# A change to a kernel

A Trainium2 kernel in Tile for eight cores. Each change is traced through the code before it is run; then its result is given, and at the end why.

## The inputs

From the reference program:

~~~python
kernel_name = 'mk_adj_preln_d2_adj_r2_1d5219'
_drawn_inputs = setup_float32
def setup_float32(seed: int=0):
    np.random.seed(seed)
    _w = jnp.asarray
    def _rec_inputs():
        import jax
        import jax.numpy as jnp
        _gk = jax.random.key(0)
        x = -0.0002928 + 1 * jax.random.normal(jax.random.fold_in(_gk, 1), (2048, 256), jnp.float32)
        _a = jax.random.bernoulli(jax.random.fold_in(_gk, 2), 0.0078125, (2048, 2048))
        _a = jnp.logical_or(_a, jnp.swapaxes(_a, -1, -2))
        _a = jnp.logical_or(_a, jnp.eye(2048, dtype=bool))
        _af = _a.astype(jnp.float32)
        _af = _af * jax.random.uniform(jax.random.fold_in(_gk, 3), (2048, 2048), jnp.float32, 0.05, 1000000000.0)
        adj = _af
        return (x, adj)
    x, adj = _rec_inputs()
    def _L0_gnn_setup():
        import jax, jax.numpy as jnp
        import numpy as np
        N_HEADS = 4
        N_HIDDEN = 256
        SLOPE = 0.01
        NEG = -1000000000.0
        key = jax.random.key(0)
        k1, k2, k3, k4 = jax.random.split(key, 4)
        N, F_IN = (4096, 256)
        h = jax.random.normal(k1, (N, F_IN), dtype=jnp.float32)
        W = jax.random.normal(k2, (F_IN, N_HIDDEN * N_HEADS), dtype=jnp.float32) * 0.05
        a = jax.random.normal(k3, (N_HEADS, 2 * N_HIDDEN, 1), dtype=jnp.float32) * 0.05
        adj_mat = jnp.where(jax.random.uniform(k4, (N, N)) < 0.01, 0.0, NEG).astype(jnp.float32)
        return {'h': h, 'adj_mat': adj_mat, 'W': W, 'a': a}
    _L0_gnn_all = _L0_gnn_setup()
    _L0_gnn_in = {k: v for k, v in _L0_gnn_all.items() if k in ('W', 'a')}
    del _L0_gnn_all
    def _L1_gnn_setup():
        import jax, jax.numpy as jnp
        import numpy as np
        N = 4096
        F_IN = 256
        F_OUT = 256
        DENSITY = 0.01
        key = jax.random.key(0)
        k_x, k_adj, k_w, k_b = jax.random.split(key, 4)
        input_features = jax.random.normal(k_x, (N, F_IN), dtype=jnp.float32)
        adj = (jax.random.uniform(k_adj, (N, N)) < DENSITY).astype(jnp.float32)
        idx = jnp.arange(N)
        adj = adj.at[idx, idx].set(1.0)
        W = jax.random.normal(k_w, (F_IN, F_OUT), dtype=jnp.float32) / np.sqrt(F_IN)
        b = jax.random.normal(k_b, (F_OUT,), dtype=jnp.float32) * 0.01
        return {'input_features': input_features, 'adj': adj, 'W': W, 'b': b}
    _L1_gnn_all = _L1_gnn_setup()
    _L1_gnn_in = {k: v for k, v in _L1_gnn_all.items() if k in ('W', 'b')}
    del _L1_gnn_all
    return {'x': x, 'adj': adj, 'L0_gnn_W': _L0_gnn_in['W'], 'L0_gnn_a': _L0_gnn_in['a'], 'L1_gnn_W': _L1_gnn_in['W'], 'L1_gnn_b': _L1_gnn_in['b']}
def setup_float32(seed=0):
    import zlib
    import numpy as np
    out = dict(_drawn_inputs(seed))
    spreads = {}
    factors = {'L1_gnn_b': 6.897}
    for name, (base, spread) in spreads.items():
        noise = np.random.default_rng([zlib.crc32(name.encode()), seed]).standard_normal(out[name].shape)
        drawn = base * np.exp(spread * noise) if base else spread * noise
        out[name] = jnp.asarray(drawn.astype(out[name].dtype))
    for name, factor in factors.items():
        out[name] = (out[name] * factor).astype(out[name].dtype)
    return out
def setup_inputs():
    return {k: jnp.asarray(v).astype(jnp.bfloat16) for k, v in setup_float32(0).items()}
~~~

## The kernel

This version passes the check below.

~~~python
import concourse.bass as bass
import concourse.tile as tile
from concourse import mybir
from concourse.libnrt import PhysicalAddress
from concourse.replica_groups import get_dma_mask_from_physical, logical_to_physical_core_id
BF = mybir.dt.bfloat16
F16 = mybir.dt.float16
F32 = mybir.dt.float32
I32 = mybir.dt.int32
ALU = mybir.AluOpType
ACT = mybir.ActivationFunctionType
AX = mybir.AxisListType
GROUPS = [list(range(8))]
N = 2048
F = 256
H = 4
NT = 16
FO = F + 1
VSQ_SAFE = (60.0 / 16.2) ** 2
PROD = (
    "uB0 uA0 uB1 pA0 uA1 uB2 pA1 uB3 uB4 pC0 uA2 pA2 uB5 pC1 uA3 uB6 pA3 pC2 uB7 uA4 pA4".split()
)
CONS = "B0 A0 B1 A1 B2 C0 B3 A2 B4 C1 B5 A3 C2 B6 A4 B7".split()
def input_shard_spec():
    core = ("core_a", "core_b", "hbm")
    return {"x": (core, None), "adj": (core, None)}
def rank_route(arm, src_rank, dst_rank):
    base = arm.logical - arm.logical % 8
    node = arm.node_id_4
    src = PhysicalAddress.from_phys(logical_to_physical_core_id(base + src_rank, node))
    dst = PhysicalAddress.from_phys(logical_to_physical_core_id(base + dst_rank, node))
    return dst.pnc, dst.rid, get_dma_mask_from_physical(src.phys, dst.phys)
def kernel(tc, ins, outs):
    nc = tc.nc
    x, adj, W, a = ins["x"], ins["adj"], ins["L0_gnn_W"], ins["L0_gnn_a"]
    W1, b1 = ins["L1_gnn_W"], ins["L1_gnn_b"]
    out = outs[0]
    with tc.sbuf_pool(name="sb", bufs=1) as sb, tc.psum_pool(name="ps", bufs=1) as ps, tc.sbuf_pool(
        name="wk", bufs=4
    ) as wk:
        def bank(shape, dt=F32, nm="pw"):
            return ps.tile(shape, dt, tag="b", bufs=8, name=nm)
        xt = sb.tile([128, 2, F], BF, name="xt")
        nc.sync.dma_start(out=xt[:], in_=x[:, :].rearrange("(p t) f -> p t f", t=2))
        a16 = sb.tile([16, 128], BF, name="a16")
        nc.sync.dma_start(out=a16[:], in_=a[:, :, :].flatten().rearrange("(r p) -> r p", p=128))
        Wt = sb.tile([128, 2, H * F], BF, name="Wt")
        for ft in range(2):
            nc.sync.dma_start(out=Wt[:, ft, :], in_=W[ft * 128 : (ft + 1) * 128, :])
        adjall = sb.tile([128, 2, N], BF, name="adjall")
        adjt = [[adjall[:, t, c * 1024 : (c + 1) * 1024] for c in range(2)] for t in range(2)]
        adjr = adj[:, :].rearrange("(p t) j -> p t j", t=2)
        for t in range(2):
            for c in range(2):
                nc.sync.dma_start(out=adjt[t][c], in_=adjr[:, t, c * 1024 : (c + 1) * 1024])
        W1t = sb.tile([128, 2, F], BF, name="W1t")
        nc.sync.dma_start(out=W1t[:], in_=W1[:, :].rearrange("(t p) f -> p t f", p=128))
        b1t = sb.tile([128, F], BF, name="b1t")
        nc.sync.dma_start(out=b1t[:], in_=b1[:].unsqueeze(0).to_broadcast([128, F]))
        def adj_block(src, t, jt):
            r = jt // 2
            s = (r % 4) * 256 + jt % 2
            return src[t][r // 4][:, s : s + 255 : 2]
        nc.scalar.preload_act_table_set("natural_log_exp_and_others")
        identt = sb.tile([128, 128], BF, name="identt")
        nc.gpsimd.memset(identt[:], 0.0)
        nc.gpsimd.affine_select(
            out=identt[:], in_=identt[:], compare_op=ALU.not_equal, fill=1.0,
            base=0, pattern=[[-1, 128]], channel_multiplier=1,
        )
        ident = identt[:]
        ones = sb.tile([128, 256], BF, name="ones")
        nc.vector.memset(ones[:], 1.0)
        hone = ones[:, 0:1]
        epst = sb.tile([128, 1], F32, name="epst")
        nc.vector.memset(epst[:], 1e-5)
        mine = sb.tile([128, 2, FO], BF, name="mine")
        nc.vector.memset(mine[:, :, F:FO], float(H))
        every2 = [sb.tile([128, 8, F], BF, name=f"res{t}") for t in range(2)]
        for t in range(2):
            nc.gpsimd.memset(every2[t][:], 0.0)
        def warmup(n):
            w_ = bank([128, 256], nm="warm")
            for _ in range(n):
                nc.tensor.matmul(w_[:], lhsT=ones[:, 0:128], rhs=ones[:], start=True, stop=True)
        def ln_a(s, nm):
            st = wk.tile([128, 6], F32, tag="bnst", name="bnst")
            nc.vector.bn_stats(st[:], s)
            mv = sb.tile([128, 2], F32, name=nm + "mv")
            nc.vector.bn_aggr(mv[:], st[:])
            return mv
        def ln_b(mv, nm):
            lnv = wk.tile([128, 1], F32, tag="lnv", name="lnv")
            nc.scalar.activation(lnv[:], mv[:, 1:2], ACT.Ln, bias=epst[:])
            rstd = sb.tile([128, 1], F32, name=nm + "rstd")
            nc.scalar.activation(rstd[:], lnv[:], ACT.Exp, scale=-0.5)
            return rstd
        def ln_relu_dve(d, s, mv, rstd):
            z = wk.tile([128, F], BF, tag="lnz", name="lnz")
            nc.vector.tensor_scalar(z[:], s, mv[:, 0:1], rstd[:], op0=ALU.subtract, op1=ALU.mult)
            nc.vector.tensor_scalar(d, z[:], 0.0, None, op0=ALU.max)
        def ln_nmr(mv, rstd, nm):
            nmr = sb.tile([128, 1], F32, name=nm + "nmr")
            nc.vector.scalar_tensor_tensor(
                nmr[:], in0=mv[:, 0:1], scalar=-1.0, in1=rstd[:], op0=ALU.mult, op1=ALU.mult
            )
            return nmr
        def ln_relu_act(d, s, rstd, nmr):
            nc.scalar.activation(d, s, ACT.Relu, bias=nmr[:], scale=rstd[:])
        amx = {}
        def amax_half(t, c):
            m = wk.tile([128, 512], BF, tag=f"mx{c}", name="mx")
            nc.vector.tensor_tensor(m[:], adjt[t][c][:, 0:512], adjt[t][c][:, 512:1024], op=ALU.max)
            amx[t, c] = m
        diag = sb.tile([128, 2, 128], BF, name="diag")
        def amax_comb(t):
            m = amx[t, 0]
            nc.vector.tensor_tensor(m[:], m[:], amx[t, 1][:], op=ALU.max)
        def amax_fold(t, w_):
            m = amx[t, 0]
            nc.vector.tensor_tensor(m[:, 0:w_], m[:, 0:w_], m[:, w_ : 2 * w_], op=ALU.max)
        am = sb.tile([128, 2], F32, name="am")
        def amax_max(t, w_):
            nc.vector.tensor_reduce(
                am[:, t : t + 1], amx[t, 0][:, 0:w_], axis=AX.X, op=ALU.max, negate=True
            )
        def amax_diag(t):
            nc.vector.tensor_scalar(diag[:, t, :], ident, am[:, t : t + 1], None, op0=ALU.mult)
        def true_max_attention(sl):
            ds = bass.ds
            one = lambda nm, shape, dt=BF: sb.tile(shape, dt, name="tm_" + nm)
            Vs = one("Vs", [128, H, 8])
            v32 = V32[:].rearrange("p t h s -> p h s t")
            vview = Vs[:].rearrange("p h (l s t) -> p h l s t", l=2, s=2)
            nc.vector.tensor_copy(vview[:, :, 0], v32)
            nc.vector.tensor_tensor(vview[:, :, 1], v32, vview[:, :, 0], op=ALU.subtract)
            zero = one("zero", [128, 128])
            nc.vector.memset(zero[:], 0.0)
            hTa = one("hTa", [128, 2, 16, 128])
            hr = one("hr", [128, F])
            hTt = one("hTt", [128, 2, 128])
            at = one("at", [128, 16, 128])
            vh = one("vh", [128, 8])
            si = one("si", [128, 1], F32)
            hq = one("hq", [128, 2, 128])
            z = one("z", [128, 16, 128], F32)
            mx = one("mx", [128, 1], F32)
            zs = one("zs", [128, 1], F32)
            E = one("E", [128, 16, 128])
            Er = one("Er", [128, 128])
            ET = one("ET", [128, 128])
            o = one("o", [128, F])
            oT = one("oT", [128, 2, 128])
            wc = one("wc", [128, 2, F])
            xa = one("xa", [128, 2, F], F32)
            nc.vector.tensor_copy(xa[:], xt[:])
            hall = every[:].rearrange("p r (t f) -> p (r t) f", t=2)
            adjv = adjall[:].rearrange("i t (r p u) -> i t r u p", r=8, u=2)
            zf = z[:].rearrange("i q p -> i (q p)")
            def init(k):
                nc.tensor.matmul(sl[k], lhsT=zero[:], rhs=zero[:], start=True, stop=False)
            def close(k):
                nc.tensor.matmul(sl[k], lhsT=zero[:], rhs=zero[:], start=False, stop=True)
            def turn(k, src):
                nc.tensor.matmul(sl[k], lhsT=src, rhs=ident, start=True, stop=True)
            with tc.For_i(0, NT, 1) as q:
                nc.vector.tensor_copy(hr[:], hall[:, ds(q, 1), 0:F].rearrange("p o f -> p (o f)"))
                for ft in range(2):
                    turn(ft, hr[:, ft * 128 : (ft + 1) * 128])
                    nc.vector.tensor_copy(hTa[:, ft, ds(q, 1), :].rearrange("f o p -> f (o p)"), sl[ft])
            with tc.For_i(0, 2, 1) as t:
                nc.vector.tensor_copy(hTt[:], hT[:, :, ds(t * 128, 128)])
                nc.vector.tensor_copy(
                    at[:].rearrange("i (r u) p -> i r u p", u=2),
                    adjv[:, ds(t, 1)].rearrange("i o r u p -> i (o r) u p"),
                )
                with tc.For_i(0, H, 1) as h:
                    nc.vector.tensor_copy(vh[:], Vs[:, ds(h, 1), :].rearrange("p o f -> p (o f)"))
                    nc.vector.tensor_copy(wc[:], Wt[:, :, ds(h * F, F)])
                    for k in range(4):
                        c = k // 2 * 4 + k % 2
                        nc.tensor.matmul(
                            sl[0][:, 0:1], lhsT=hTt[:, k % 2, :], rhs=vh[:, c : c + 1], start=k == 0, stop=k == 3
                        )
                    nc.vector.tensor_copy(si[:], sl[0][:, 0:1])
                    with tc.For_i(0, NT, 1) as q:
                        nc.vector.tensor_copy(hq[:], hTa[:, :, ds(q, 1), :].rearrange("f k o p -> f k (o p)"))
                        for k in range(4):
                            c = k // 2 * 4 + 2 + k % 2
                            nc.tensor.matmul(
                                sl[0], lhsT=vh[:, c : c + 1].to_broadcast([128, 128]), rhs=hq[:, k % 2],
                                start=k == 0, stop=k == 3,
                            )
                        nc.vector.tensor_scalar(
                            z[:, ds(q, 1), :].rearrange("i o p -> i (o p)"), sl[0], si[:], None, op0=ALU.add
                        )
                    nc.vector.scalar_tensor_tensor(zf, in0=zf, scalar=0.01, in1=zf, op0=ALU.mult, op1=ALU.max)
                    nc.vector.tensor_tensor(z[:], z[:], at[:], op=ALU.add)
                    nc.vector.tensor_reduce(mx[:], zf, axis=AX.X, op=ALU.max, negate=True)
                    nc.scalar.activation(E[:].rearrange("i q p -> i (q p)"), zf, ACT.Exp, bias=mx[:], accum_out=zs[:])
                    nc.vector.tensor_scalar(zs[:], zs[:], float(H), None, op0=ALU.mult)
                    nc.vector.reciprocal(zs[:], zs[:])
                    init(1)
                    init(2)
                    with tc.For_i(0, NT, 1) as q:
                        nc.vector.tensor_copy(Er[:], E[:, ds(q, 1), :].rearrange("i o p -> i (o p)"))
                        nc.vector.tensor_copy(hr[:], hall[:, ds(q, 1), 0:F].rearrange("p o f -> p (o f)"))
                        turn(0, Er[:])
                        nc.vector.tensor_copy(ET[:], sl[0])
                        for k in range(2):
                            nc.tensor.matmul(
                                sl[1 + k], lhsT=ET[:], rhs=hr[:, k * 128 : (k + 1) * 128], start=False, stop=False
                            )
                    for k in range(2):
                        close(1 + k)
                        nc.vector.tensor_scalar(o[:, k * 128 : (k + 1) * 128], sl[1 + k], zs[:], None, op0=ALU.mult)
                    for k in range(2):
                        turn(3 * k, o[:, k * 128 : (k + 1) * 128])
                        nc.vector.tensor_copy(oT[:, k], sl[3 * k])
                    for c in range(2):
                        cs = slice(c * 128, (c + 1) * 128)
                        for k in range(2):
                            nc.tensor.matmul(sl[1 + c], lhsT=oT[:, k], rhs=wc[:, k, cs], start=k == 0, stop=k == 1)
                        acc_ = xa[:, ds(t, 1), cs].rearrange("i o f -> i (o f)")
                        nc.vector.tensor_tensor(acc_, acc_, sl[1 + c], op=ALU.add)
            nc.vector.tensor_copy(xt[:], xa[:])
            nc.vector.memset(Wt[:], 0.0)
        sched = tc.manual_schedule(
            engines={
                mybir.EngineType.PE, mybir.EngineType.Activation, mybir.EngineType.DVE, mybir.EngineType.Pool
            }
        )
        sched.__enter__()
        warmup(14)
        mv0 = ln_a(xt[:, 0, :], "l00")
        rs0 = ln_b(mv0, "l00")
        mv1 = ln_a(xt[:, 1, :], "l01")
        rs1 = ln_b(mv1, "l01")
        aT = sb.tile([128, 16], BF, name="aT")
        pa = bank([128, 16], BF)
        nc.tensor.transpose(pa[:], a16[:], ident[0:16, 0:16])
        nc.vector.tensor_copy(aT[:], pa[:])
        aTv = aT[:].rearrange("p (h s t) -> p h t s", h=H, s=2, t=2)
        z0 = [wk.tile([128, F], BF, tag="lnz", name="lnz") for t in range(2)]
        for t, (mv, rs) in enumerate(((mv0, rs0), (mv1, rs1))):
            nc.vector.tensor_scalar(z0[t][:], xt[:, t, :], mv[:, 0:1], rs[:], op0=ALU.subtract, op1=ALU.mult)
        for t in range(2):
            nc.vector.tensor_scalar(mine[:, t, 0:F], z0[t][:], 0.0, None, op0=ALU.max)
        WT = [sb.tile([128, 8, 128], BF, name=f"WT{ft}") for ft in range(2)]
        hT = sb.tile([128, 2, F], BF, name="hT")
        pT = bank([128, 2, F], BF)
        for ft in range(2):
            for half in range(2):
                p = bank([128, 4, 128], BF)
                for c in range(4):
                    lo = (half * 4 + c) * 128
                    nc.tensor.transpose(p[:, c, :], Wt[:, ft, lo : lo + 128], ident)
                nc.scalar.copy(WT[ft][:, half * 4 : half * 4 + 4, :], p[:])
        for t in range(2):
            for ft in range(2):
                nc.tensor.transpose(pT[:, ft, t * 128 : (t + 1) * 128], mine[:, t, ft * 128 : (ft + 1) * 128], ident)
        GT = sb.tile([128, NT, 2, 128], BF, name="GT")
        pG = {}
        def g_trans(t, q):
            p = bank([128, 4, 128], nm="pG")
            pG[t, q] = p
            for k in range(4):
                nc.tensor.matmul(
                    p[:, k, :], lhsT=adj_block(adjt, t, q * 4 + k), rhs=ident, start=k == 0, stop=False
                )
        def g_exp(t, q):
            p = pG[t, q]
            nc.tensor.matmul(
                p[:], lhsT=ones[:, 0:128], rhs=diag[:, t : t + 1, :].to_broadcast([128, 4, 128]),
                start=False, stop=True,
            )
            nc.scalar.activation(GT[:, q * 4 : q * 4 + 4, t, :], p[:], ACT.Exp)
        pv = bank([128, 2, 2 * H])
        def vmm(ft):
            for h in range(H):
                for dt in range(2):
                    nc.tensor.matmul(
                        pv[:, ft, h * 2 : h * 2 + 2], lhsT=WT[ft][:, h * 2 + dt, :], rhs=aTv[:, h, dt, :],
                        start=dt == 0, stop=dt == 1,
                    )
        amax_half(0, 0)
        nc.scalar.copy(hT[:], pT[:])
        g_trans(0, 0)
        g_trans(0, 1)
        vmm(0)
        warmup(2)
        vmm(1)
        amax_half(0, 1)
        V = sb.tile([128, 2, H, 2], BF, name="V")
        nc.scalar.copy(V[:].rearrange("p t h s -> p t (h s)"), pv[:])
        amax_comb(0)
        ssq = sb.tile([128, 1], BF, name="ssq")
        vsq = wk.tile([128, 16], F32, tag="vsq", name="vsq")
        with nc.allow_low_precision(reason="compared with a bound that has slack"):
            nc.scalar.activation(vsq[:], pv[:].rearrange("p t c -> p (t c)"), ACT.Square, accum_out=ssq[:])
        V32 = sb.tile([128, 2, H, 2], F32, name="V32")
        nc.scalar.copy(V32[:].rearrange("p t h s -> p t (h s)"), pv[:])
        gate = sb.tile([128, 2], F32, name="gate")
        flag = sb.tile([1, 1], I32, name="flag")
        pd = bank([128, 2, H])
        for t in range(2):
            for ft in range(2):
                nc.tensor.matmul(
                    pd[:, t, :], lhsT=hT[:, ft, t * 128 : (t + 1) * 128], rhs=V[:, ft, :, 1],
                    start=ft == 0, stop=ft == 1,
                )
        pq = bank([128, 1])
        nc.tensor.matmul(pq[:], lhsT=ones[:, 0:128], rhs=ssq[:], start=True, stop=True)
        amax_half(1, 0)
        amax_fold(0, 256)
        dmine = sb.tile([128, 2, H], F32, name="dmine")
        nc.vector.tensor_scalar(gate[:, 0:1], pq[:], VSQ_SAFE, None, op0=ALU.is_le)
        nc.vector.tensor_scalar(gate[:, 1:2], pq[:], VSQ_SAFE, -0.99, op0=ALU.is_le, op1=ALU.mult)
        nc.scalar.copy(dmine[:], pd[:])
        dall = sb.tile([128, 8, 8], F32, name="dall")
        every = sb.tile([128, 8, 2 * FO], BF, name="every")
        with tc.collective(
            replica_groups=GROUPS, shared_outs=[dall[:], every[:]], sems=2, stream="gh"
        ) as cc:
            incs = [
                cc.remote_dma_broadcast_einops(o_, i_, remote_sem=cc.sems[k], repeat="R p f -> S p R f")
                for k, (o_, i_) in enumerate((
                    (dall[:], dmine[:].rearrange("p t h -> p (t h)")),
                    (every[:], mine[:].rearrange("p t f -> p (t f)")),
                ))
            ]
            cc.wait_inc(cc.sems[0], incs[0], acquire=[dall[:]])
            cc.wait_inc(cc.sems[1], incs[1], acquire=[every[:]])
        C = sb.tile([128, H, F], BF, name="C")
        S99 = sb.tile([128, H, F], F32, name="S99")
        pS = []
        for hp in range(2):
            p = bank([128, 2, F])
            pS.append(p)
            for h2 in range(2):
                for ft in range(2):
                    h = hp * 2 + h2
                    nc.tensor.matmul(
                        p[:, h2, :], lhsT=V[:, ft, h, 0:1].to_broadcast([128, 128]), rhs=hT[:, ft, :],
                        start=ft == 0, stop=ft == 1,
                    )
        g_trans(0, 2)
        g_trans(0, 3)
        g_trans(1, 0)
        g_trans(1, 1)
        amax_fold(0, 128)
        amax_half(1, 1)
        amax_max(0, 128)
        amax_comb(1)
        amax_diag(0)
        amax_fold(1, 256)
        amax_fold(1, 128)
        amax_max(1, 128)
        amax_diag(1)
        v = sb.tile([128, NT, H], F32, name="v")
        w = sb.tile([128, NT, H], F32, name="w")
        nd = sb.tile([128, NT, H], F32, name="nd")
        dv = dall[:].rearrange("p r (t h) -> p (r t) h", t=2)
        nc.gpsimd.tensor_scalar(flag[:], gate[0:1, 0:1], 0.5, None, op0=ALU.is_lt)
        dg = sb.tile([128, NT, H], F32, name="dg")
        nc.gpsimd.tensor_scalar(dg[:], dv, gate[:, 0:1], 1.0, op0=ALU.mult, op1=ALU.mult)
        nc.gpsimd.tensor_scalar(nd[:], dv, gate[:, 1:2], 1.0, op0=ALU.mult, op1=ALU.mult)
        for hp in range(2):
            nc.scalar.activation(C[:, hp * 2 : hp * 2 + 2, :], pS[hp][:], ACT.Exp, scale=gate[:, 1:2])
            if hp == 0:
                nc.scalar.activation(v[:], dg[:], ACT.Exp)
                nc.scalar.activation(w[:], dg[:], ACT.Exp, scale=0.01)
        g_exp(0, 0)
        g_exp(0, 1)
        g_exp(1, 0)
        g_exp(1, 1)
        for q in (2, 3):
            g_trans(1, q)
            g_exp(0, q)
            g_exp(1, q)
        nc.scalar.activation(S99[:], C[:], ACT.Ln)
        jt_of = {name: i for i, name in enumerate(CONS)}
        Us, Ps = {}, {}
        def u_dve(n):
            jt = jt_of[n]
            U = wk.tile([128, H, F], BF, tag="U", bufs=5, name="U")
            for h in range(H):
                nc.vector.tensor_scalar(
                    U[:, h, :], C[:, h, :], w[:, jt, h : h + 1], v[:, jt, h : h + 1], op0=ALU.mult, op1=ALU.max
                )
            Us[n] = U
        def u_act(n):
            jt = jt_of[n]
            U = wk.tile([128, H, F], BF, tag="UA", bufs=3, name="UA")
            for h in range(H):
                nc.scalar.activation(U[:, h, :], S99[:, h, :], ACT.Relu, bias=nd[:, jt, h : h + 1])
            for h in range(H):
                nc.scalar.activation(U[:, h, :], U[:, h, :], ACT.Exp, bias=dg[:, jt, h : h + 1])
            Us[n] = U
        def product(n, eng):
            jt = jt_of[n]
            P = wk.tile([128, H, F], BF, tag="P", bufs=8, name="P")
            g = GT[:, jt : jt + 1].rearrange("p k t i -> p k (t i)")
            eng.tensor_tensor(P[:], Us[n][:], g.to_broadcast([128, H, F]), op=ALU.mult)
            Ps[n] = P
        for n in CONS:
            if n[0] == "C":
                u_act(n)
        for op in PROD:
            n = op[1:]
            if op[0] == "u":
                u_dve(n)
            else:
                product(n, nc.vector)
            if n[0] == "B":
                product(n, nc.gpsimd)
        O = [[bank([128, 512], nm="O") for h in range(H)] for t in range(2)]
        def attend(n, t):
            jt = jt_of[n]
            hj = every[:, jt // 2, (jt % 2) * FO : (jt % 2 + 1) * FO]
            for h in range(H):
                nc.tensor.matmul(
                    O[t][h][:, 0:FO], lhsT=Ps[n][:, h, t * 128 : (t + 1) * 128], rhs=hj,
                    start=jt == 0, stop=jt == NT - 1,
                )
        for n in CONS[:-3]:
            for t in range(2):
                attend(n, t)
        for n in CONS[-3:]:
            attend(n, 0)
        for n in CONS[-3:]:
            attend(n, 1)
        A = [[sb.tile([128, N // 2], BF, name=f"A{t}{c}") for c in range(2)] for t in range(2)]
        def mask(t, c):
            nc.vector.tensor_scalar(A[t][c][:], adjt[t][c], 0.0, None, op0=ALU.not_equal)
        for t, c in ((0, 0), (0, 1), (1, 0)):
            mask(t, c)
        acc = sb.tile([128, 2, N // 2], BF, name="acc")
        def row_acc(t):
            nc.gpsimd.tensor_tensor(acc[:, t], A[t][0][:], A[t][1][:], op=ALU.add)
        row_acc(0)
        unsafe = nc.values_load(
            flag[:],
            skip_runtime_bounds_check_because="a comparison wrote it",
        )
        x1 = sb.tile([128, 2, F], F32, name="x1")
        h1 = [sb.tile([128, F], BF, name=f"h1{t}") for t in range(2)]
        every1 = [sb.tile([128, 8, F], BF, name=f"ev1{t}") for t in range(2)]
        rz = sb.tile([128, 2, H], F32, name="rz")
        Y = [sb.tile([128, H, F], BF, name=f"Y{t}") for t in range(2)]
        YT = [sb.tile([128, H, 2, 128], BF, name=f"YT{t}") for t in range(2)]
        px = {}
        def recip(t, h):
            nc.vector.reciprocal(rz[:, t, h : h + 1], O[t][h][:, F:FO])
        def evac(t, h):
            if h % 2 == 0:
                nc.vector.tensor_scalar(Y[t][:, h, :], O[t][h][:, 0:F], rz[:, t, h : h + 1], None, op0=ALU.mult)
            else:
                nc.scalar.activation(Y[t][:, h, :], O[t][h][:, 0:F], ACT.Copy, scale=rz[:, t, h : h + 1])
        pY = {}
        def transp(t, hp):
            p = bank([128, 2, 2, 128], BF)
            pY[t, hp] = p
            for h2 in range(2):
                for ft in range(2):
                    nc.tensor.transpose(p[:, h2, ft, :], Y[t][:, hp * 2 + h2, ft * 128 : (ft + 1) * 128], ident)
        def ycopy(t, hp, act):
            dst = YT[t][:, hp * 2 : hp * 2 + 2]
            if act:
                nc.scalar.copy(dst, pY[t, hp][:])
            else:
                nc.vector.tensor_copy(dst, pY[t, hp][:])
        def resid(t):
            px[t] = bank([128, F], nm="px")
            nc.tensor.matmul(px[t][:], lhsT=ident, rhs=xt[:, t, :], start=True, stop=False)
        def proj(t, hp):
            for h in (2 * hp, 2 * hp + 1):
                for ft in range(2):
                    nc.tensor.matmul(
                        px[t][:], lhsT=YT[t][:, h, ft, :], rhs=Wt[:, ft, h * F : (h + 1) * F],
                        start=False, stop=h == H - 1 and ft == 1,
                    )
        mvs = {}
        def layer_norm(t, between=lambda: None):
            st = wk.tile([128, 6], F32, tag="bnst", name="bnst")
            nc.vector.bn_stats(st[:], px[t][:])
            between()
            mv = sb.tile([128, 2], F32, name=f"l1{t}mv")
            nc.vector.bn_aggr(mv[:], st[:])
            zp = wk.tile([128, F], F32, tag="zp", name="zp")
            nc.vector.tensor_scalar(zp[:], px[t][:], mv[:, 0:1], 0.0, op0=ALU.subtract, op1=ALU.max)
            mvs[t] = mv, zp
        def layer_out(cc, t):
            mv, zp = mvs[t]
            rs = ln_b(mv, f"l1{t}")
            nc.vector.tensor_scalar(h1[t][:], zp[:], rs[:], None, op0=ALU.mult)
            return cc.remote_dma_broadcast_einops(
                every1[t][:], h1[t][:], remote_sem=cc.sems[t], repeat="R p f -> S p R f"
            )
        AT = sb.tile([128, NT, F], BF, name="AT")
        pc = bank([128, 8, 2, 2], nm="pc")
        def colcnt(half):
            for jp in range(half * 4, half * 4 + 4):
                for k in range(2):
                    for t in range(2):
                        nc.tensor.matmul(
                            pc[:, jp, k, t : t + 1], lhsT=adj_block(A, t, jp * 2 + k), rhs=hone,
                            start=True, stop=True,
                        )
        def a_trans(jp, act):
            p = bank([128, 2, 2, 128], BF)
            for k in range(2):
                for t in range(2):
                    nc.tensor.transpose(p[:, k, t, :], adj_block(A, t, jp * 2 + k), ident)
            dst = AT[:, jp * 2 : jp * 2 + 2, :]
            if act:
                nc.scalar.copy(dst, p[:].rearrange("p k t i -> p k (t i)"))
            else:
                nc.vector.tensor_copy(dst, p[:].rearrange("p k t i -> p k (t i)"))
        cnts = sb.tile([128, 8, 2], F32, name="cnts")
        cntr = sb.tile([128, 8, 2], F32, name="cntr")
        rows = sb.tile([128, 2], F32, name="rows")
        with tc.collective(
            replica_groups=GROUPS, shared_outs=[every1[0][:], every1[1][:], cntr[:]], sems=3, stream="g1"
        ) as cc:
            for h in (1, 0, 3, 2):
                recip(0, h)
            for h in (0, 1, 2, 3):
                evac(0, h)
            with tc.If(unsafe > 0):
                true_max_attention([O[1][h][:, 384:512] for h in range(H)])
            transp(0, 0)
            transp(0, 1)
            resid(0)
            for h in (1, 0, 3, 2):
                recip(1, h)
            for h in (0, 1, 3):
                evac(1, h)
            ycopy(0, 0, False)
            ycopy(0, 1, True)
            evac(1, 2)
            proj(0, 0)
            transp(1, 0)
            proj(0, 1)
            transp(1, 1)
            resid(1)
            ycopy(1, 0, False)
            ycopy(1, 1, True)
            mask(1, 1)
            row_acc(1)
            proj(1, 0)
            proj(1, 1)
            layer_norm(0)
            inc0 = layer_out(cc, 0)
            a_trans(0, True)
            layer_norm(1)
            inc1 = layer_out(cc, 1)
            for t in range(2):
                nc.scalar.copy(x1[:, t, :], px[t][:])
            colcnt(0)
            a_trans(1, False)
            colcnt(1)
            nc.vector.tensor_reduce(cnts[:], pc[:], axis=AX.X, op=ALU.add)
            incc = cc.remote_dma_broadcast_einops(
                cntr[:], cnts[:], remote_sem=cc.sems[2], rearrange="R p S f -> S p R f"
            )
            for jp in range(2, 8):
                a_trans(jp, jp % 2 == 0)
            for t, inc in ((0, inc0), (1, inc1)):
                cc.wait_inc(cc.sems[t], inc, acquire=[every1[t][:]])
            cc.wait_inc(cc.sems[2], incc, acquire=[cntr[:]])
        for w_ in (512, 256, 128):
            nc.vector.tensor_tensor(acc[:, :, 0:w_], acc[:, :, 0:w_], acc[:, :, w_ : 2 * w_], op=ALU.add)
        nc.vector.tensor_reduce(rows[:], acc[:, :, 0:128], axis=AX.X, op=ALU.add)
        deg = sb.tile([128, 2], F32, name="deg")
        nc.vector.tensor_reduce(deg[:], cntr[:].rearrange("p r t -> p t r"), axis=AX.X, op=ALU.add)
        rdeg = sb.tile([128, 2], F32, name="rdeg")
        nc.vector.reciprocal(rdeg[:], deg[:])
        Z = [bank([128, 2, 128], nm="Z") for t in range(2)]
        def z_part(tj, t, fts=(0, 1)):
            for ft in fts:
                for r in range(8):
                    nc.tensor.matmul(
                        Z[t][:, ft, :], lhsT=every1[tj][:, r, ft * 128 : (ft + 1) * 128],
                        rhs=AT[:, 2 * r + tj, t * 128 : (t + 1) * 128],
                        start=tj == 0 and r == 0 and ft == 0, stop=tj == 1 and r == 7 and ft == 1,
                    )
        z_part(0, 0)
        z_part(0, 1, (0,))
        z_part(1, 0)
        z_part(0, 1, (1,))
        ratio = sb.tile([128, 2], F32, name="ratio")
        nc.vector.tensor_tensor(ratio[:], rows[:], rdeg[:], op=ALU.mult)
        for t in range(2):
            nc.vector.scalar_tensor_tensor(
                x1[:, t, :], in0=b1t[:], scalar=ratio[:, t : t + 1], in1=x1[:, t, :], op0=ALU.mult, op1=ALU.add
            )
        with tc.collective(replica_groups=GROUPS, shared_outs=[e[:] for e in every2], sems=2, stream="g2") as cc:
            for t in range(2):
                Zb = sb.tile([128, 2, 128], BF, name=f"Zb{t}")
                nc.scalar.copy(Zb[:, 0, :], Z[t][:, 0, :])
                nc.vector.tensor_copy(Zb[:, 1, :], Z[t][:, 1, :])
                pz = bank([128, F])
                for ft in range(2):
                    nc.tensor.matmul(pz[:], lhsT=Zb[:, ft, :], rhs=W1t[:, ft, :], start=ft == 0, stop=ft == 1)
                nc.vector.scalar_tensor_tensor(
                    every2[t][:, 0, :], in0=pz[:], scalar=rdeg[:, t : t + 1], in1=x1[:, t, :],
                    op0=ALU.mult, op1=ALU.add,
                )
                if t == 0:
                    z_part(1, 1)
            for arm in tc.SwitchCoreId([mybir.EngineType.Pool], n=128):
                rank = arm.logical % 8
                if rank:
                    pid, rid, mask = rank_route(arm, rank, 0)
                    for t in range(2):
                        cc.remote_dma(
                            every2[t][:, rank, :], every2[t][:, 0, :], remote_sem=cc.sems[t],
                            pid=pid, routing_id=rid, dma_engine_mask=mask,
                        )
                else:
                    cc.wait_entry_barrier(synchronizes=[])
                    total = sum(bin(rank_route(arm, r, 0)[2]).count("1") for r in range(1, 8))
                    for t in range(2):
                        cc.wait_inc(cc.sems[t], total, acquire=[every2[t][:]])
        sched.__exit__(None, None, None)
        outr = out[:, :].rearrange("(r p t) f -> p r t f", r=8, t=2)
        for t in range(2):
            nc.sync.dma_start(out=outr[:, :, t, :], in_=every2[t][:])
~~~

## The check

Each version is built for the chip and then run in the instruction-level simulator with its race detector on. The run must end, and the outputs must be finite and agree with the reference within bounds. A version can fail by a data race, a semaphore race, a deadlock, NaN or inf, wrong values, a read of memory that it has not written, or a refusal by the build. The simulator fills memory that was never written with NaN and refuses most reads of bytes that still belong to an earlier tile. Tile gives a tile its slot at its first write; tiles of one tag take their slots in the order in which the code first writes them, while other ready work may be reordered; a deadlock over slots is found when the kernel is built. The race detector takes semaphore waits and drains, with what follows from them, as order. Queue order serves between TensorE's matmuls and transposes, except in the row-tile case below; on another engine it does not order a compute instruction's write after an earlier compute instruction's read, whatever the distance. It also counts as data races, when nothing orders them, two engines on one PSUM bank and 32-partition quadrant, reads included; two matmuls from different row tiles of one tiling mode into one bank and quadrant; and two Pool instructions in which different Q7 cores both read or both write the same 16 partitions, the cores being counted from each operand's start partition. A wait on an engine's compute instruction covers its earlier compute instructions. Most reads of SBUF or PSUM bytes last written under another tensor's name are refused, padding included.

## Change 1, to the kernel above

~~~diff
--- before.py
+++ after.py
@@ -18,9 +18,9 @@
 FO = F + 1
 VSQ_SAFE = (60.0 / 16.2) ** 2
 PROD = (
-    "uB0 uA0 uB1 pA0 uA1 uB2 pA1 uB3 uB4 pC0 uA2 pA2 uB5 pC1 uA3 uB6 pA3 pC2 uB7 uA4 pA4".split()
+    "uB0 uB1 uA0 uA1 pA0 uB2 pA1 uB3 uB4 pC0 uA2 pA2 uB5 pC1 uB6 uA3 pA3 uA4 pC2 pA4 pC3".split()
 )
-CONS = "B0 A0 B1 A1 B2 C0 B3 A2 B4 C1 B5 A3 C2 B6 A4 B7".split()
+CONS = "B0 A0 B1 A1 B2 C0 B3 A2 B4 C1 B5 A3 B6 C2 A4 C3".split()
 def input_shard_spec():
     core = ("core_a", "core_b", "hbm")
     return {"x": (core, None), "adj": (core, None)}
@@ -50,9 +50,8 @@
         adjall = sb.tile([128, 2, N], BF, name="adjall")
         adjt = [[adjall[:, t, c * 1024 : (c + 1) * 1024] for c in range(2)] for t in range(2)]
         adjr = adj[:, :].rearrange("(p t) j -> p t j", t=2)
-        for t in range(2):
-            for c in range(2):
-                nc.sync.dma_start(out=adjt[t][c], in_=adjr[:, t, c * 1024 : (c + 1) * 1024])
+        for t, lo, hi in ((0, 0, 1024), (0, 1024, 2048), (1, 0, 1024), (1, 1024, 1536), (1, 1536, 2048)):
+            nc.sync.dma_start(out=adjall[:, t, lo:hi], in_=adjr[:, t, lo:hi])
         W1t = sb.tile([128, 2, F], BF, name="W1t")
         nc.sync.dma_start(out=W1t[:], in_=W1[:, :].rearrange("(t p) f -> p t f", p=128))
         b1t = sb.tile([128, F], BF, name="b1t")
@@ -112,6 +111,9 @@
             m = wk.tile([128, 512], BF, tag=f"mx{c}", name="mx")
             nc.vector.tensor_tensor(m[:], adjt[t][c][:, 0:512], adjt[t][c][:, 512:1024], op=ALU.max)
             amx[t, c] = m
+        def amax_more(t, lo):
+            m = amx[t, 0]
+            nc.vector.tensor_tensor(m[:], m[:], adjt[t][1][:, lo : lo + 512], op=ALU.max)
         diag = sb.tile([128, 2, 128], BF, name="diag")
         def amax_comb(t):
             m = amx[t, 0]
@@ -125,7 +127,8 @@
                 am[:, t : t + 1], amx[t, 0][:, 0:w_], axis=AX.X, op=ALU.max, negate=True
             )
         def amax_diag(t):
-            nc.vector.tensor_scalar(diag[:, t, :], ident, am[:, t : t + 1], None, op0=ALU.mult)
+            eng = nc.vector if t else nc.gpsimd
+            eng.tensor_scalar(diag[:, t, :], ident, am[:, t : t + 1], 1.0, op0=ALU.mult, op1=ALU.mult)
         def true_max_attention(sl):
             ds = bass.ds
             one = lambda nm, shape, dt=BF: sb.tile(shape, dt, name="tm_" + nm)
@@ -255,10 +258,18 @@
                 for c in range(4):
                     lo = (half * 4 + c) * 128
                     nc.tensor.transpose(p[:, c, :], Wt[:, ft, lo : lo + 128], ident)
-                nc.scalar.copy(WT[ft][:, half * 4 : half * 4 + 4, :], p[:])
-        for t in range(2):
-            for ft in range(2):
-                nc.tensor.transpose(pT[:, ft, t * 128 : (t + 1) * 128], mine[:, t, ft * 128 : (ft + 1) * 128], ident)
+                dst = WT[ft][:, half * 4 : half * 4 + 4, :]
+                if (ft, half) == (0, 1):
+                    nc.vector.tensor_copy(dst, p[:])
+                else:
+                    nc.scalar.copy(dst, p[:])
+            if ft == 0:
+                for t in range(2):
+                    for dt in range(2):
+                        nc.tensor.transpose(
+                            pT[:, dt, t * 128 : (t + 1) * 128], mine[:, t, dt * 128 : (dt + 1) * 128], ident
+                        )
+                nc.vector.tensor_copy(hT[:], pT[:])
         GT = sb.tile([128, NT, 2, 128], BF, name="GT")
         pG = {}
         def g_trans(t, q):
@@ -284,7 +295,6 @@
                         start=dt == 0, stop=dt == 1,
                     )
         amax_half(0, 0)
-        nc.scalar.copy(hT[:], pT[:])
         g_trans(0, 0)
         g_trans(0, 1)
         vmm(0)
@@ -300,7 +310,7 @@
             nc.scalar.activation(vsq[:], pv[:].rearrange("p t c -> p (t c)"), ACT.Square, accum_out=ssq[:])
         V32 = sb.tile([128, 2, H, 2], F32, name="V32")
         nc.scalar.copy(V32[:].rearrange("p t h s -> p t (h s)"), pv[:])
-        gate = sb.tile([128, 2], F32, name="gate")
+        gate = sb.tile([128, 3], F32, name="gate")
         flag = sb.tile([1, 1], I32, name="flag")
         pd = bank([128, 2, H])
         for t in range(2):
@@ -349,27 +359,26 @@
         g_trans(1, 0)
         g_trans(1, 1)
         amax_fold(0, 128)
-        amax_half(1, 1)
         amax_max(0, 128)
-        amax_comb(1)
         amax_diag(0)
-        amax_fold(1, 256)
-        amax_fold(1, 128)
-        amax_max(1, 128)
+        amax_more(1, 0)
+        amax_more(1, 512)
+        amax_max(1, 512)
         amax_diag(1)
         v = sb.tile([128, NT, H], F32, name="v")
         w = sb.tile([128, NT, H], F32, name="w")
         nd = sb.tile([128, NT, H], F32, name="nd")
         dv = dall[:].rearrange("p r (t h) -> p (r t) h", t=2)
-        nc.gpsimd.tensor_scalar(flag[:], gate[0:1, 0:1], 0.5, None, op0=ALU.is_lt)
         dg = sb.tile([128, NT, H], F32, name="dg")
+        nc.gpsimd.tensor_scalar(gate[:, 2:3], gate[:, 0:1], 0.01, 1.0, op0=ALU.mult, op1=ALU.mult)
         nc.gpsimd.tensor_scalar(dg[:], dv, gate[:, 0:1], 1.0, op0=ALU.mult, op1=ALU.mult)
         nc.gpsimd.tensor_scalar(nd[:], dv, gate[:, 1:2], 1.0, op0=ALU.mult, op1=ALU.mult)
+        nc.gpsimd.tensor_scalar(flag[:], gate[0:1, 0:1], 0.5, None, op0=ALU.is_lt)
         for hp in range(2):
             nc.scalar.activation(C[:, hp * 2 : hp * 2 + 2, :], pS[hp][:], ACT.Exp, scale=gate[:, 1:2])
             if hp == 0:
-                nc.scalar.activation(v[:], dg[:], ACT.Exp)
-                nc.scalar.activation(w[:], dg[:], ACT.Exp, scale=0.01)
+                nc.scalar.activation(v[:], dv, ACT.Exp, scale=gate[:, 0:1])
+                nc.scalar.activation(w[:], dv, ACT.Exp, scale=gate[:, 2:3])
         g_exp(0, 0)
         g_exp(0, 1)
         g_exp(1, 0)
@@ -428,7 +437,7 @@
                 attend(n, t)
         for n in CONS[-3:]:
             attend(n, 0)
-        for n in CONS[-3:]:
+        for n in CONS[-3:-1]:
             attend(n, 1)
         A = [[sb.tile([128, N // 2], BF, name=f"A{t}{c}") for c in range(2)] for t in range(2)]
         def mask(t, c):
@@ -527,31 +536,29 @@
                 recip(0, h)
             for h in (0, 1, 2, 3):
                 evac(0, h)
+            transp(0, 0)
+            transp(0, 1)
+            ycopy(0, 0, False)
+            ycopy(0, 1, True)
+            attend(CONS[-1], 1)
             with tc.If(unsafe > 0):
                 true_max_attention([O[1][h][:, 384:512] for h in range(H)])
-            transp(0, 0)
-            transp(0, 1)
             resid(0)
+            proj(0, 0)
+            proj(0, 1)
             for h in (1, 0, 3, 2):
                 recip(1, h)
-            for h in (0, 1, 3):
+            for h in (0, 1, 2, 3):
                 evac(1, h)
-            ycopy(0, 0, False)
-            ycopy(0, 1, True)
-            evac(1, 2)
-            proj(0, 0)
             transp(1, 0)
-            proj(0, 1)
             transp(1, 1)
             resid(1)
-            ycopy(1, 0, False)
+            layer_norm(0, lambda: ycopy(1, 0, False))
             ycopy(1, 1, True)
-            mask(1, 1)
-            row_acc(1)
             proj(1, 0)
             proj(1, 1)
-            layer_norm(0)
             inc0 = layer_out(cc, 0)
+            mask(1, 1)
             a_trans(0, True)
             layer_norm(1)
             inc1 = layer_out(cc, 1)
@@ -561,6 +568,8 @@
             a_trans(1, False)
             colcnt(1)
             nc.vector.tensor_reduce(cnts[:], pc[:], axis=AX.X, op=ALU.add)
+            for t in range(2):
+                nc.gpsimd.tensor_tensor(acc[:, t, 0:512], acc[:, t, 0:512], acc[:, t, 512:1024], op=ALU.add)
             incc = cc.remote_dma_broadcast_einops(
                 cntr[:], cnts[:], remote_sem=cc.sems[2], rearrange="R p S f -> S p R f"
             )
@@ -569,7 +578,7 @@
             for t, inc in ((0, inc0), (1, inc1)):
                 cc.wait_inc(cc.sems[t], inc, acquire=[every1[t][:]])
             cc.wait_inc(cc.sems[2], incc, acquire=[cntr[:]])
-        for w_ in (512, 256, 128):
+        for w_ in (256, 128):
             nc.vector.tensor_tensor(acc[:, :, 0:w_], acc[:, :, 0:w_], acc[:, :, w_ : 2 * w_], op=ALU.add)
         nc.vector.tensor_reduce(rows[:], acc[:, :, 0:128], axis=AX.X, op=ALU.add)
         deg = sb.tile([128, 2], F32, name="deg")
@@ -591,10 +600,11 @@
         z_part(0, 1, (1,))
         ratio = sb.tile([128, 2], F32, name="ratio")
         nc.vector.tensor_tensor(ratio[:], rows[:], rdeg[:], op=ALU.mult)
-        for t in range(2):
+        def x1b(t):
             nc.vector.scalar_tensor_tensor(
                 x1[:, t, :], in0=b1t[:], scalar=ratio[:, t : t + 1], in1=x1[:, t, :], op0=ALU.mult, op1=ALU.add
             )
+        x1b(0)
         with tc.collective(replica_groups=GROUPS, shared_outs=[e[:] for e in every2], sems=2, stream="g2") as cc:
             for t in range(2):
                 Zb = sb.tile([128, 2, 128], BF, name=f"Zb{t}")
@@ -609,6 +619,7 @@
                 )
                 if t == 0:
                     z_part(1, 1)
+                    x1b(1)
             for arm in tc.SwitchCoreId([mybir.EngineType.Pool], n=128):
                 rank = arm.logical % 8
                 if rank:
~~~

### Trace

1. The hunks, in order.
 - `PROD`/`CONS`: B7 becomes C3. Touches tags "U" (5), "UA" (3) and "P" (8).
 - The adjacency load becomes five DMAs into `adjall`.
 - New `amax_more`.
 - `amax_diag(0)` moves to Pool.
 - One `WT` copy goes to VectorE. The `pT` transposes and the `hT` copy move up.
 - `gate` gains column 2.
 - The row 1 maximum is rebuilt from `amx[1, 0]`.
 - `v` and `w` are computed from `dv`; the `flag` write moves later.
 - The last `attend(…, 1)` moves into the g1 collective.
 - The block around the `If` is reordered: `row_acc(1)` goes and `mask(1, 1)` moves.
 - Pool folds `acc` once, and the later fold list loses 512.
 - `x1b` is split per t.

2. Is the new `CONS` complete? It holds B0..B6, A0..A4 and C0..C3, which is 7+5+4 = 16 names for jt 0..15. `PROD` has u and p for A0..A4, u for B0..B6 and p for C0..C3. Every name is produced once, so this closes.

3. Can tag "UA" with 3 slots deadlock on four C tiles? `u_act` for C0..C3 is written before `PROD`. C3's first ScalarE write waits for a release, which is C0's by `pC0` on VectorE. Before `pC0` VectorE needs `C`, `v`, `w`, `GT` and the Us of B0..B4, A0 and A1, none of which follows `u_act(C3)` on ScalarE. No cycle.

4. Tag "P", 8 slots. Write order is B0 B1 A0 B2 A1 B3 B4 C0 | A2 B5 C1 B6 A3 C2 A4 C3. The ninth, A2, needs B0 consumed, which needs nothing later. B5 needs A0, second in `CONS`. C2, the 14th, needs C0, sixth in `CONS`, which is in the first eight. A4 needs B3, seventh in `CONS`, already written. C3 needs A2, eighth in `CONS`, already written. Each slot comes from a tile whose predecessors in `CONS` exist. For C3 the `t = 1` read is deferred, but no later P tile wants its slot. Closed.

5. Tag "U", 5 slots. Order is B0 B1 A0 A1 B2 | B3 B4 A2 B5 B6 A3 A4. B3 and B4 find slots at the latest after `pA0` and `pA1`, both emitted earlier; A2, B5, B6, A3 and A4 need, with VectorE's earlier products, at most the Pool products of B0, B1 and B2, also emitted earlier. Those Pool products use first-eight P slots. Closed.

6. Adjacency. The column ranges for t=1 are 0..1024, 1024..1536 and 1536..2048, so all 2048 are covered. `amax_half(1, 0)` covers columns 0..1023 in 512 lanes. `amax_more(1, 0)` and `(1, 512)` add the two halves of `adjt[1][1]`. `amax_max(1, 512)` reduces all 512 lanes. The maximum is complete.

7. `amax_diag(0)` on Pool has SBUF operands `ident` and `am`, and `diag` in SBUF; the PSUM restriction is not met. The multiplication by 1.0 changes nothing. VectorE writes `am` earlier, a dependence that Tile tracks.

8. `pT` is first written after both halves of ft=0, and `hT` follows on VectorE with a PSUM source and SBUF destination. `mine` is complete above it. `vmm`, `pS` and `pd` come later. Closed.

9. `gate[:, 2:3]` is written by Pool before `w` reads it as ScalarE's scale. `v = exp(gate0·dv)` equals the old `exp(dg)`, and `w = exp(0.01·gate0·dv)` equals the old one. `dg` and `nd` still exist for `u_act`. Pool's instructions here start on partition 0, so the core mapping is consistent.

10. The deferred `attend(CONS[-1], 1)`: jt=15 gives `stop=True`, and it stands before the `If` and before `recip(1, h)`. The `If` writes columns 384..511 of `O[1]` with `start=True`, which clears bits but not data; the sums 0..256 are finished. Are there free banks for `transp(0, 0)` and `(0, 1)` before the `If`? All eight are O; `recip` and `evac` of t=0 come first and release four. Closed.

11. The residual order. `resid(0)` and `proj(0, ·)` stay after the `If`, which replaces `xt` and zeroes `Wt`. `YT[0]` made before it is only the factor multiplied by `Wt`. `layer_norm(0, lambda: ycopy(1, 0, False))` runs after `transp(1, 0)`, and `px[0]` is closed by `proj(0, 1)`. `proj(1, ·)` comes after both `ycopy` calls. Closed.

12. `mask(1, 1)` after `inc0`: `A[1][1]` is first read by `adj_block(A, 1, …)` with r ≥ 4. `a_trans(0)` uses r=0 and `colcnt(0)` uses jp 0..3, both in c=0. The mask precedes them all. Closed for `A`.

13. Who now writes `acc`? The tile is `[128, 2, 1024]`. Its only first writer is `row_acc(t)`: `nc.gpsimd.tensor_tensor(acc[:, t], A[t][0][:], A[t][1][:], op=ALU.add)`. The remaining call is `row_acc(0)`, right after the definition; it fills `acc[:, 0]`. The diff removes `row_acc(1)` along with the old `mask(1, 1)`, and re-adds only `mask(1, 1)`. Is another call hidden between hunks? The unchanged lines there are the `x1` copies, `colcnt(0)` and `a_trans(1, False)`; none writes `acc`.

14. The new fold, `nc.gpsimd.tensor_tensor(acc[:, t, 0:512], acc[:, t, 0:512], acc[:, t, 512:1024], …)`, runs for t=0 and t=1. At t=0 both inputs hold the row sums. At t=1 both inputs, 512 bf16 lanes each, have never been written under `acc`. Moreover its write to `acc[:, 1, 0:512]` comes after the read and cannot supply it. This read is unconditional on every core.

15. Downstream: the folds of 256 and 128 over `acc[:, :, …]` are the right continuation of a 512-wide sum for t=0. For t=1 they carry the unwritten contents into `rows[:, 1]`, then `ratio[:, 1]`, `x1b(1)`, `every2[1]` and the output. With NaN fill the output would be NaN as well, but the first event is the read of unwritten bytes.

16. `x1b(1)` after `z_part(1, 1)` still precedes t=1's `scalar_tensor_tensor` on `x1[:, 1, :]`. The order is sound apart from the bad `ratio`.

17. Weighing: slots, banks and the rest of the order close. One fault is certain on every schedule: removing `row_acc(1)` leaves `acc[:, 1]` without a writer while Pool's new fold reads it. It should show as a read of never-written memory, with NaN in the output as the consequence if the run goes on.

Verdict before the run: it reads memory that it has not written, or goes out of bounds (chance of passing: 3 in 100).

### Result

The version read memory that it had not written, or went out of bounds.

~~~text
concourse.bass_interp.WorkerFailure: Worker process crashed during simulation: 1 (exit code 1), 2 (exit code 1), 5 (exit code 1), 7 (exit code 1)
Worker 1 raised RuntimeError: Attempt to read data for sbuf tensor acc_627 (id: 89) accessed memory that's uninitialized
(The other workers' errors are in this exception's `raised`, and on stderr.)
~~~

## Why change 1 failed

Another version passed the same check. Against the failing version:

~~~diff
--- before.py
+++ after.py
@@ -559,6 +559,7 @@
             proj(1, 1)
             inc0 = layer_out(cc, 0)
             mask(1, 1)
+            row_acc(1)
             a_trans(0, True)
             layer_norm(1)
             inc1 = layer_out(cc, 1)
~~~

The message names `acc_627`, the tile `acc`, shaped `[128, 2, N // 2]`. Its halves are first written only by `row_acc(t)`, which stores `A[t][0] + A[t][1]` into `acc[:, t]`. The passing kernel called `row_acc(0)` after the masks and `row_acc(1)` right after `mask(1, 1)`. The change moves `mask(1, 1)` below `inc0 = layer_out(cc, 0)` and drops `row_acc(1)`.

`row_acc(0)` still fills `acc[:, 0]`. The added Pool loop `nc.gpsimd.tensor_tensor(acc[:, t, 0:512], acc[:, t, 0:512], acc[:, t, 512:1024], op=ALU.add)` then runs for t = 0 and t = 1. At t = 1 both inputs are bytes nobody wrote. The message gives the tensor, not the instruction, but only this Pool read touches unwritten bytes of `acc`: the later folds read columns 0 to 511, which it writes. The deciding rule is the check's: most reads of memory that was not written are refused, this Pool `tensor_tensor` read among them.

The repair's single line `row_acc(1)`, after `mask(1, 1)` and before the fold, writes all 1024 columns of `acc[:, 1]`. This cures the fault.

A chip would go wrong too: whatever bytes lay there would pass through `rows[:, 1]`, `ratio[:, 1]` and `x1b(1)` into the `b1t` term of `every2[1]`, hence the output (not run).

The trace in hindsight. The forecast was right. Steps 13 and 14 decided it: `acc` has one writer function, only `row_acc(0)` is still called, and the new fold reads both halves.

Step 5's conclusion holds on a recount. With 5 slots A2 needs three releases, of which `pA0` and `pA1`, which are VectorE's, give two; B5, B6, A3 and A4 need four, five, six and seven. So besides VectorE products A2 and B5 rest on one Pool product, B6 on two, A3 and A4 on three. No cycle results.

The repaired version's pass settles the doubts over slots and the moved `attend` for the simulator. The body of the `If` is built, but by estimate these inputs do not enter it: the squares behind `gate` sum to about 3.3, below `VSQ_SAFE`, about 13.7.

To carry over. When a change moves a pair of helper calls and re-adds one, list every remaining call that writes the tile and compare its index range with what each new read covers, here `acc[:, 1]`.
